# A change to a kernel

A Trainium2 kernel in raw Bass. Each change is traced through the code before it is run; then its result is given, and at the end why.

## The inputs

From the reference program:

~~~python
kernel_name = 'mk_seq_postln_d1_jaxref_r4_8599d7'
~~~

The reference program's inputs, by name, type and shape:

~~~text
L0_attn_x: float32 [8, 1024, 256]
L0_attn_wq: float32 [256, 64]
L0_attn_bq: float32 [64]
L0_attn_wk: float32 [256, 64]
L0_attn_bk: float32 [64]
L0_attn_wv: float32 [256, 64]
L0_attn_bv: float32 [64]
L0_attn_wo: float32 [64, 256]
L0_attn_bo: float32 [256]
L0_ffn_wqkv: float32 [2, 256, 1536]
L0_ffn_q_scale: float32 [2, 64]
L0_ffn_k_scale: float32 [2, 64]
L0_ffn_wo: float32 [2, 512, 256]
L0_ffn_ln_g: float32 [2, 256]
L0_ffn_ln_b: float32 [2, 256]
L0_ffn_w1: float32 [2, 256, 1364]
L0_ffn_b1: float32 [2, 1364]
L0_ffn_w2: float32 [2, 682, 256]
L0_ffn_b2: float32 [2, 256]
~~~

## The kernel

This version passes the check below. Parts that the changes do not touch are left out, as marked.

~~~python
from contextlib import ExitStack
import concourse.bass as bass
from concourse import mybir
ALU = mybir.AluOpType
ACT = mybir.ActivationFunctionType
AX = mybir.AxisListType
F32 = mybir.dt.float32
F32R = mybir.dt.float32r
P = 128
B = 8
S = 1024
NW = S // P
E = 256
KE = E // P
D = 64
H = 8
INNER = H * D
DEPTH = 2
HID = E * 4 * 2 // 3
HF = HID // P
HR = HID - HF * P
W1C = 2 * HF + 1
GR = 64
EPS = 1e-5
NORM_FLOOR = 1e-24
BIG = 3e38
MASK1 = 1e11
MASK2 = 1e24
O_QKV, O_WO = 0, KE * 3 * INNER
O_W1 = O_WO + (INNER // P) * E
O_W2 = O_W1 + KE * W1C * P
NWC = O_W2 + (HF + 1) * E
WCH = DEPTH * NWC // B
TABW = NW * 4 * D
ROWS = S + 1
PB1 = W1C
NPAR = E + 2 * KE + PB1
def post_norm_block(nc, x, wqk, wv, wo0, bqk, bvo, w_all, b2, par, tab_base, tab_scale, masks, cmask, eye, zrow, out):
    x_d = nc.dram_tensor("x_rows", [(DEPTH * B) * ROWS, E], F32).ap()
    mid_d = nc.dram_tensor("mid_rows", [B * ROWS, P], F32).ap()
    wh_d = nc.dram_tensor("w_high", [P, DEPTH * NWC], F32).ap()
    wl_d = nc.dram_tensor("w_low", [P, DEPTH * NWC], F32).ap()
    tab_d = nc.dram_tensor("rope_tables", [P, DEPTH * TABW], F32).ap()
    attention_phase(nc, x, wqk, wv, wo0, bqk, bvo, w_all, tab_base, tab_scale, cmask, eye, zrow,
                    x_d, mid_d, wh_d, wl_d, tab_d)
    layers_phase(nc, b2, par, masks, eye, x_d, mid_d, wh_d, wl_d, tab_d, out)
def need(engine, semaphore, value):
    if not isinstance(value, int) or value > 0:
        engine.wait_ge(semaphore, value)
def three_pass(pe, out, lhs, rhs, start, stop):
    (lh, ll), (rh, rl) = lhs, rhs
    pe.matmul(out, lh, rh, start=start, stop=False)
    pe.matmul(out, lh, rl, start=False, stop=False)
    return pe.matmul(out, ll, rh, start=False, stop=stop)
def attention_phase(nc, x, wqk, wv, wo0, bqk, bvo, w_all, tab_base, tab_scale, cmask, eye, zrow,
                    x_d, mid_d, wh_d, wl_d, tab_d):
    with ExitStack() as ctx:
        def sb(name, shape, dt=F32):
            return ctx.enter_context(nc.sbuf_tensor(name, shape, dt))
        def ps(name, shape):
            return ctx.enter_context(nc.psum_tensor(name, shape, F32))
        def sem(name):
            return ctx.enter_context(nc.semaphore(name))
# ... lines 64 to 97 left out
        py = ps("a_py", [P, 512])
# ... lines 99 to 116 left out
        CONSTS = 16 * (8 + DEPTH)
        def evacs(j):
            return (j + 1 + 3) // 4
        before = [sum(evacs(m) for m in range(j)) for j in range(NW + 1)]
        PER = before[NW]
        @block.sync
        def _(sp):
# ... lines 124 to 136 left out
            def batch(i, parity, more):
                b, nxt = 2 * i + parity, 1 - parity
                if more:
                    need(sp, p_xT, b * (NW // 2))
                    need(sp, s_xbo, b)
                    sp.dma_start(x_nat[:, nxt], x[bass.ds((b + 1) * S, S), :].rearrange("(t p) e -> p t e", p=P))\
                        .then_inc(x_in[nxt], 16)
                need(sp, s_rawl, b)
                sp.dma_start(raw[:], w_all[:, bass.ds(b * WCH, WCH)]).then_inc(raw_in, 16)
                for j in range(NW):
# ... lines 147 to 224 left out
        def _(dve):
# ... lines 226 to 231 left out
            with dve.Fori(0, B // 2) as i:
                for par_ in range(2):
# ... lines 234 to 246 left out
                    def softmax_low(j):
                        nk = j + 1
                        dve.wait_ge(p_s, NW * b + j + 1)
                        dve.memset(took[:, j:j + 1], 0.0)
                        dve.tensor_tensor_reduce(prob[:, j % 2, 0:nk * P], score[j % 2][:, 0:nk * P],
                                                 cm[:, S - nk * P:S], 1.0, BIG, ALU.add, ALU.min,
                                                 low[:, j:j + 1]).then_inc(s_low, 1)
                    def normalise_z(j):
                        dve.wait_ge(s_exp, NW * b + j + 1)
                        dve.reciprocal(rinv[:, j:j + 1], rsum[:, j:j + 1]).then_inc(s_rinv, 1)
                        dve.wait_ge(s_rinv, NW * b + j + 1)
                        dve.wait_ge(p_z, NW * b + j + 1)
                        dve.tensor_scalar(z[:, j % 2, 0:D], pz[:, 0:D], rinv[:, j:j + 1], None, ALU.mult).then_inc(z_done, 1)
                    def turned_z(j):
                        dve.wait_ge(p_zT, NW * b + j + 1)
                        dve.tensor_copy(zT[:, j % 2], py[0:D, 0:P]).then_inc(zT_done, 1)
                    def residual_stats(j):
                        dve.wait_ge(p_y, NW * b + j + 1)
                        dve.wait_ge(s_xbo, b + 1)
                        dve.tensor_tensor(y[:, j % 2], py[:, 0:E], x_bo[:, j], ALU.add).then_inc(y_done, 1)
                        dve.wait_ge(y_done, NW * b + j + 1)
                        dve.bn_stats(stats[:, j], y[:, j % 2])
                        dve.drain()
                        dve.bn_aggr(mv[:, j], stats[:, j]).then_inc(s_mv, 1)
                        dve.wait_ge(s_mv, NW * b + j + 1)
                        dve.tensor_scalar(mv[:, j, 1:2], mv[:, j, 1:2], EPS, None, ALU.add).then_inc(s_ve, 1)
                    def layernorm(j):
                        dve.wait_ge(s_rstd, NW * b + j + 1)
                        dve.wait_ge(x1_out[j % 2], 16 * (NW // 2) * b + 16 * (j // 2))
                        dve.tensor_scalar(x1[:, j % 2], y[:, j % 2], mv[:, j, 0:1], rstd[:, j:j + 1],
                                          ALU.subtract, ALU.mult).then_inc(x1_done, 1)
# ... lines 278 to 325 left out
                    def scores(j):
                        nk = j + 1
                        if j >= 2:
                            pe.wait_ge(s_low, NW * b + j - 1)
                        for c in range(0, nk * P, 512):
                            w = min(512, nk * P - c)
                            ins = pe.matmul(score[j % 2][:, c:c + w], qT[:, j * P:(j + 1) * P], kT[:, c:c + w],
                                            start=True, stop=True)
                        ins.then_inc(p_s, 1)
                    def turn_probs(j):
                        nk = j + 1
                        pe.wait_ge(s_exp, NW * b + j + 1)
                        for n in range(evacs(j)):
                            m = before[j] + n
                            if m >= 2:
                                pe.wait_ge(pT_done, PER * b + m - 1)
                            for c in range(4 * n, min(4 * n + 4, nk)):
                                ins = pe.transpose(turn[m % 2][:, (c - 4 * n) * P:(c - 4 * n + 1) * P],
                                                   prob[:, j % 2, c * P:(c + 1) * P], ident[:])
                            ins.then_inc(p_pT, 1)
                    def values(j):
                        pe.wait_ge(pT_done, PER * b + before[j + 1])
                        if j == 0:
                            pe.wait_ge(v_done, b + 1)
                        else:
                            pe.wait_ge(z_done, NW * b + j)
                        for c in range(j + 1):
                            ins = pe.matmul(pz[:, 0:D], pT[:, j % 2, c, :], v[:, c, :], start=c == 0, stop=c == j)
                        ins.then_inc(p_z, 1)
                    def turn_z(j):
                        pe.wait_ge(z_done, NW * b + j + 1)
                        pe.wait_ge(y_done, NW * b + j)
                        pe.transpose(py[:, 0:P], z[:, j % 2], ident[:]).then_inc(p_zT, 1)
                    def project(j):
                        pe.wait_ge(zT_done, NW * b + j + 1)
                        pe.matmul(py[:, 0:E], zT[:, j % 2], wo_s[:], start=True, stop=True).then_inc(p_y, 1)
# ... lines 362 to 373 left out
class Tile:
    def __init__(self, i, off, layer):
        self.i, self.off, self.layer = i, off, layer
        self.window = off % NW
        self.batch = i + off // NW
        self.first = self.window == 0
    def done(self, per, more=0):
        return per * NW * self.i + per * self.off + more
    def slot(self, ring):
        return self.off % ring
    def uses(self, ring, more=0):
        return NW // ring * self.i + self.off // ring + more
    def is_number(self, n):
        return isinstance(self.i, int) and NW * self.i + self.off == n
TILES = DEPTH * B * NW
LAYER = B * NW
LAG_MAX = 5
class Step:
    def __init__(self, i, w, layer=None):
        self.i, self.w, self.layer = i, w, layer
        self.even = w % 2 == 0
    def tile(self, lag):
        off = self.w - lag
        if isinstance(self.i, int):
            g = NW * self.i + off
            return Tile(self.i, off, g // LAYER) if 0 <= g < TILES else None
        return Tile(self.i, off, self.layer)
def all_steps(engine, step, peel_last=False):
    last = DEPTH * B - (1 if peel_last else 0)
    for w in range(NW):
        step(Step(0, w))
# ... lines 405 to 407 left out
    for w in range(NW):
        step(Step(B, w))
    with engine.Fori(B + 1, last) as i:
        for w in range(NW):
            step(Step(i, w, 1))
    if peel_last:
        for w in range(NW):
            step(Step(last, w))
    for w in range(LAG_MAX):
        step(Step(DEPTH * B, w))
def layers_phase(nc, b2, par, masks, eye, x_d, mid_d, wh_d, wl_d, tab_d, out):
    with ExitStack() as ctx:
        def sb(name, shape, dt=F32):
            return ctx.enter_context(nc.sbuf_tensor(name, shape, dt))
        def ps(name, shape):
            return ctx.enter_context(nc.psum_tensor(name, shape, F32))
        def sem(name):
            return ctx.enter_context(nc.semaphore(name))
# ... lines 426 to 435 left out
        sq = sb("squares", [P, 2 * H, D])
        ss = sb("norms_sq", [P, 2 * H])
        r = sb("inv_norm", [P, 2, 2 * H])
        rt = sb("norm_clipped", [P, 2 * H])
        rope_a, rope_b = sb("rope_cos", [P, 2, H, D]), sb("rope_sin", [P, 2, H, D])
        qn, kn = sb("q_rot", [P, INNER]), sb("k_rot", [P, INNER])
# ... lines 442 to 468 left out
        p_wide = [ps("p_wide0", [P, 512]), ps("p_wide1", [P, 512])]
        p_val = ps("p_values", [P, 512])
        p_mix = ps("p_mixed", [P, 512])
        consts_in = sem("consts_in")
        w_in = {n: sem(f"w_{n}_in") for n in ("qkv", "wo", "w1", "w2")}
        tab_in = sem("tab_in")
        x_in = [sem(f"x_in{n}") for n in range(4)]
        x1_in = [sem(f"x1_in{n}") for n in range(2)]
        mid_out = [sem(f"mid_out{n}") for n in range(2)]
        shifted_in = [sem(f"shifted_in{n}") for n in range(2)]
        x_out = [sem(f"x_out{n}") for n in range(2)]
        out_out = [sem(f"out_out{n}") for n in range(2)]
        pe_qT, pe_kT, pe_xT, pe_oT, pe_hT = (sem(f"pe_{n}_turned") for n in ("q", "k", "x", "o", "h"))
        pe_q, pe_k, pe_v = (sem(f"pe_{n}_product") for n in ("q", "k", "v"))
        pe_s, pe_pT, pe_pv = sem("pe_scores"), sem("pe_p_turned"), sem("pe_values")
        pe_wo, pe_w1, pe_w2 = sem("pe_wo"), sem("pe_w1"), sem("pe_w2")
        act_qT, act_kT, act_xT, act_oT, act_hT = (sem(f"act_{n}T_h") for n in ("q", "k", "x", "o", "h"))
        act_sq = [sem("act_q_squares"), sem("act_k_squares")]
        act_v, act_exp, act_pT = sem("act_v"), sem("act_exp"), sem("act_pT")
        act_gelu, act_gT = sem("act_gelu"), sem("act_gT_h")
        dve_qT, dve_kT, dve_xT, dve_oT, dve_hT = (sem(f"dve_{n}T_l") for n in ("q", "k", "x", "o", "h"))
        dve_least, dve_qr, dve_kr = sem("dve_least"), sem("dve_q_rope"), sem("dve_k_rope")
        dve_ss = [sem("dve_q_norms_sq"), sem("dve_k_norms_sq")]
        dve_rinv, dve_o, dve_mid = sem("dve_rinv"), sem("dve_o"), sem("dve_mid")
        dve_mv, dve_hn, dve_hv = sem("dve_mean_var"), sem("dve_h_norm"), sem("dve_hT")
        dve_gt, dve_gT = sem("dve_gated"), sem("dve_gT_l")
        dve_x, dve_fmv, dve_out = sem("dve_x_new"), sem("dve_f_mean_var"), sem("dve_out")
        pool_half = sem("pool_half")
        pool_ve, pool_rstd, pool_fve, pool_frstd = (sem(f"pool_{n}") for n in ("ve", "rstd", "fve", "frstd"))
        pool_r1, pool_res = sem("pool_residual_part"), sem("pool_residual")
        pool_q, pool_ka, pool_k = (sem(f"pool_{n}") for n in ("q", "k_sum", "k"))
        pool_rt = [sem("pool_q_clip"), sem("pool_k_clip")]
        pool_r = [sem("pool_q_inv_norm"), sem("pool_k_inv_norm")]
        block = ctx.enter_context(nc.Block())
        CONSTS = 16 * (3 + DEPTH)
        w_at = {"qkv": (O_QKV, O_WO), "wo": (O_WO, O_W1), "w1": (O_W1, O_W2), "w2": (O_W2, NWC)}
        def weight(name, chunks):
            a, b = w_at[name]
            return tuple(t[:, a:b].rearrange("p (k n) -> p k n", k=chunks) for t in (wh, wl))
        wqkv, wo, w1, w2 = (weight("qkv", KE), weight("wo", INNER // P), weight("w1", KE), weight("w2", HF + 1))
        def blocks_of(t):
            own = t.slot(2)
            return [own] if t.first else [1 - own, own]
        def key_columns(t):
            own = t.slot(2)
            return slice(own * P, own * P + P) if t.first else slice(0, 2 * P)
        def pair_done(t, per, more=0):
            return per * (NW // 2) * t.i + per * (t.off // 2) + more
        @block.sync
        def _(sp):
            def load_weights(name, layer):
                a, b = w_at[name]
                c = layer * NWC
                sp.dma_start(wh[:, a:b].bitcast(F32), wh_d[:, c + a:c + b]).then_inc(w_in[name], 16)
                sp.dma_start(wl[:, a:b].bitcast(F32), wl_d[:, c + a:c + b]).then_inc(w_in[name], 16)
            def load_tables(layer):
                sp.dma_start(tab[:], tab_d[:, layer * TABW:(layer + 1) * TABW].rearrange(
                    "p (w c d) -> p w c d", w=NW, c=4)).then_inc(tab_in, 16)
            def load_x(t):
                row = t.batch * ROWS + 1 + t.window * P
                n = t.slot(4)
                sp.dma_start(x_sb[:, n, 0:E], x_d[bass.ds(row, P), :]).then_inc(x_in[n], 16)
                sp.dma_start(x_sb[:, n, E:E + P], x_d[bass.ds(row - 1, P), P:E]).then_inc(x_in[n], 16)
# ... lines 532 to 543 left out
            def step(st_):
                if st_.i is not None and isinstance(st_.i, int) and st_.i == B:
                    if st_.w == 0:
                        sp.wait_ge(pe_v, LAYER)
                        load_weights("qkv", 1)
                        sp.wait_ge(dve_qr, LAYER)
                        load_tables(1)
                    if st_.w == 2:
# ... lines 552 to 559 left out
                t = st_.tile(1)
                if t and t.layer == 1:
                    need(sp, pool_res, t.done(1, -1))
                    row = (t.batch - B) * ROWS + 1 + t.window * P
                    sp.dma_start(x1[:, t.slot(2)], x_d[bass.ds(row, P), :]).then_inc(x1_in[t.slot(2)], 16)
                t = st_.tile(3)
                if t:
                    need(sp, mid_out[t.slot(2)], 16 * t.uses(2, 1))
                    prev = Tile(t.i, t.off - 1, t.layer)
                    need(sp, mid_out[prev.slot(2)], 16 * prev.uses(2, 1))
                    row = mid_row(t) - 1
                    sp.dma_start(shifted[:, t.slot(2)], mid_d[bass.ds(row, P), :]).then_inc(shifted_in[t.slot(2)], 16)
                t = st_.tile(5)
# ... lines 573 to 576 left out
                t = st_.tile(2)
# ... lines 578 to 581 left out
                t = st_.tile(-2)
                if t:
                    need(sp, dve_mid, t.done(1, -3))
                    if t.layer == 1:
                        for back in (0, 1):
                            src = Tile(t.i - B, t.off - back, 0)
                            need(sp, x_out[src.slot(2)], 16 * src.uses(2, 1))
                    load_x(t)
                t = st_.tile(5)
# ... lines 591 to 594 left out
            def mid_row(t):
                return (t.batch - t.layer * B) * ROWS + 1 + t.window * P
# ... lines 597 to 602 left out
        def _(pool):
# ... lines 604 to 607 left out
            def step(st_):
                t = st_.tile(5)
# ... lines 610 to 615 left out
                t = st_.tile(3)
                if t:
                    n = t.slot(2)
                    pool.wait_ge(dve_mv, t.done(1, 1))
                    pool.tensor_tensor(ve[:, n:n + 1], mv[:, n, 1:2], eps[:, 0:1], ALU.add).then_inc(pool_ve, 1)
                    pool.wait_ge(pool_ve, t.done(1, 1))
                    pool.tensor_tensor(rstd[:, n:n + 1], ve[:, n:n + 1], half[:, 0:1], ALU.pow).then_inc(pool_rstd, 1)
                t = st_.tile(2)
                if t:
                    pool.wait_ge(dve_mid, t.done(1, 1))
                    need(pool, dve_x, t.done(1, -3))
                    n = t.slot(4)
                    if t.layer == 0:
                        pool.tensor_tensor(res[:, n], mid[:, t.slot(2)], b2_s[:, 0], ALU.add).then_inc(pool_res, 1)
                    else:
                        pool.tensor_tensor(res[:, n], mid[:, t.slot(2)], b2_s[:, 1], ALU.add).then_inc(pool_r1, 1)
                        pool.wait_ge(x1_in[t.slot(2)], 16 * t.uses(2, 1 - LAYER // 2))
                        pool.wait_ge(pool_r1, t.done(1, 1 - LAYER))
                        pool.tensor_tensor(res[:, n], res[:, n], x1[:, t.slot(2)], ALU.add).then_inc(pool_res, 1)
                t = st_.tile(0)
                if t:
                    slot = t.slot(2)
                    def inverse_norms(n):
                        heads = slice(n * H, (n + 1) * H)
                        pool.tensor_scalar(rt[:, heads], ss[:, heads], NORM_FLOOR, None, ALU.max).then_inc(pool_rt[n], 1)
                        pool.wait_ge(pool_rt[n], t.done(1, 1))
                        pool.tensor_tensor(r[:, slot, heads], rt[:, heads], half[:, heads], ALU.pow)\
                            .then_inc(pool_r[n], 1)
                    pool.wait_ge(dve_ss[1], t.done(1, 1))
                    pool.tensor_tensor(rope_a[:, 1], rope_a[:, 1], rope_b[:, 1], ALU.add).then_inc(pool_ka, 1)
                    inverse_norms(1)
                    pool.wait_ge(pool_r[1], t.done(1, 1))
                    pool.wait_ge(pool_ka, t.done(1, 1))
                    need(pool, pe_kT, t.done(1))
                    pool.tensor_tensor(kn[:].rearrange("p (h d) -> p h d", h=H), rope_a[:, 1],
                                       r[:, slot, H:2 * H].unsqueeze(2).to_broadcast([P, H, D]), ALU.mult)\
                        .then_inc(pool_k, 1)
                    pool.wait_ge(dve_ss[0], t.done(1, 1))
                    need(pool, pe_qT, t.done(1))
                    pool.tensor_tensor(qn[:].rearrange("p (h d) -> p h d", h=H), rope_a[:, 0], rope_b[:, 0], ALU.add)\
                        .then_inc(pool_q, 1)
                    inverse_norms(0)
            all_steps(pool, step)
        @block.scalar
        def _(act):
            act.wait_ge(consts_in, CONSTS)
            def step(st_):
                t, u = st_.tile(0), st_.tile(-1)
                def turned_x(u):
                    act.wait_ge(pe_xT, u.done(1, 1))
                    act.activation(xT_h[:], p_mix[:, 0:E].rearrange("p (k t) -> p k t", k=KE), ACT.Copy).then_inc(act_xT, 1)
                if t and t.is_number(0):
                    turned_x(t)
                a = st_.tile(1)
                if a:
                    act.wait_ge(pe_qT, a.done(1, 1))
                    act.activation(qT_h[:], p_turn[0][:].rearrange("p (c t) -> p c t", t=P), ACT.Copy).then_inc(act_qT, 1)
                    act.wait_ge(pe_kT, a.done(1, 1))
                    act.activation(kT_h[:, :, a.slot(2), :], p_turn[1][:].rearrange("p (c t) -> p c t", t=P), ACT.Copy)\
                        .then_inc(act_kT, 1)
                c = st_.tile(2)
                if c:
                    act.wait_ge(pe_oT, c.done(1, 1))
                    act.activation(oT_h[:], p_val[:].rearrange("p (k t) -> p k t", t=P), ACT.Copy).then_inc(act_oT, 1)
                def probabilities(group):
                    cols = key_columns(a)
                    for h in range(4 * group, 4 * group + 4):
                        act.wait_ge(dve_least, a.done(H, h + 1))
                        act.activation(prob[:, h, cols], prob[:, h, cols], ACT.Exp, bias=least[:, h:h + 1],
                                       scale=-1.0, accum_out=rsum[:, h:h + 1]).then_inc(act_exp, 1)
                def squares(n, product):
                    act.wait_ge(product, t.done(1, 1))
                    need(act, dve_ss[n], t.done(1))
                    act.activation(sq[:, n * H:(n + 1) * H], p_wide[1 - n][:].rearrange("p (h d) -> p h d", h=H),
                                   ACT.Square).then_inc(act_sq[n], 1)
                def turned_probs(group):
                    own = blocks_of(a)
                    for n in range(2):
                        act.wait_ge(pe_pT, a.done(4, 2 * group + n + 1))
                        src = p_turn[n][:].rearrange("p (h b t) -> p h b t", h=2, b=2)
                        act.activation(pT[:, group, 2 * n:2 * n + 2, own[0] if a.first else slice(0, 2), :],
                                       src[:, :, own[0] if a.first else slice(0, 2), :], ACT.Copy).then_inc(act_pT, 1)
                if a:
                    probabilities(0)
                if t:
                    squares(1, pe_k)
                if a:
                    probabilities(1)
                    turned_probs(0)
                if t:
                    squares(0, pe_q)
                if a:
                    turned_probs(1)
                f = st_.tile(4)
                if st_.even and f:
                    act.wait_ge(dve_hv, pair_done(f, 1, 1))
                    act.activation(hT_h[:], hv[:], ACT.Copy).then_inc(act_hT, 1)
                if t:
                    act.wait_ge(pe_v, t.done(1, 1))
                    act.activation(v[:, t.slot(4)], p_wide[0][:], ACT.Copy).then_inc(act_v, 1)
                if u and not (st_.even and f):
                    turned_x(u)
                if st_.even and f:
                    def gate(n):
                        act.wait_ge(pe_w1, pair_done(f, HF + 1, n + 1))
                        need(act, dve_gt, pair_done(f, HF + 1, n - 1))
                        bank = p_wide[(n + 1) % 2]
                        col = 2 * KE + HF + n
                        if n < HF:
                            act.activation(gel[:, n % 2], bank[:, 2 * P:4 * P], ACT.Gelu,
                                           bias=par_s[:, f.layer, col:col + 1]).then_inc(act_gelu, 1)
                        else:
                            act.activation(gel[0:HR, n % 2], bank[GR:GR + HR, 0:2 * P], ACT.Gelu,
                                           bias=par_s[GR:GR + HR, f.layer, col:col + 1]).then_inc(act_gelu, 1)
                    def high(n):
                        rows = P if n < HF else HR
                        act.wait_ge(dve_gt, pair_done(f, HF + 1, n + 1))
                        act.activation(gT_h[0:rows, n], gt[0:rows, n % 3], ACT.Copy).then_inc(act_gT, 1)
                    gate(0)
# ... lines 735 to 742 left out
        def _(dve):
            dve.wait_ge(consts_in, CONSTS)
            def step(st_):
                a, t, c, g, e = (st_.tile(n) for n in (1, 0, 2, 3, 5))
                u, f = st_.tile(-1), st_.tile(4)
                def turned_x(u):
                    dve.wait_ge(act_xT, u.done(1, 1))
                    dve.tensor_tensor(xT_l[:], p_mix[:, 0:E].rearrange("p (k t) -> p k t", k=KE),
                                      xT_h[:].bitcast(F32), ALU.subtract).then_inc(dve_xT, 1)
# ... lines 752 to 764 left out
                if e:
# ... lines 766 to 768 left out
                    if e.layer == 0:
                        need(dve, x_out[n], 16 * e.uses(2))
                    elif e.is_number(LAYER) or e.is_number(LAYER + 1):
                        dve.wait_ge(x_out[n], 16 * LAYER // 2)
# ... lines 773 to 778 left out
                    dve.wait_ge(shifted_in[n], 16 * g.uses(2, 1))
                    dve.bn_stats(st[:, n, 0], mid[:, n, 0:P])
                    dve.bn_stats(st[:, n, 1], shifted[:, n])
                final = e and e.layer == 1
                if g or final:
                    dve.drain()
                if g:
                    dve.bn_aggr(mv[:, g.slot(2)], st[:, g.slot(2)]).then_inc(dve_mv, 1)
                if final:
                    dve.bn_aggr(fmv[:, e.slot(2)], fst[:, e.slot(2)]).then_inc(dve_fmv, 1)
                def least_of(group):
                    cols = key_columns(a)
                    dve.wait_ge(pe_s, a.done(2, group + 1))
                    if group == 0:
                        dve.wait_ge(pool_r[0], a.done(1, 1))
                    at = 2 * a.slot(2) + group
                    dve.memset(took[:, at:at + 1], 0.0)
                    for h in range(4 * group, 4 * group + 4):
                        c0 = h % 4 // 2 * 2 * P
                        dve.tensor_tensor_reduce(prob[:, h, cols], p_score[h % 2][:, c0 + cols.start:c0 + cols.stop],
                                                 mask[:, a.slot(2), cols], r[:, a.slot(2), h:h + 1], BIG,
                                                 ALU.add, ALU.min, least[:, h:h + 1]).then_inc(dve_least, 1)
                def rotary(n, raised, last):
                    dve.wait_ge(act_sq[n], t.done(1, 1))
                    need(dve, last, t.done(1))
                    if n == 1 and (t.is_number(0) or t.is_number(LAYER)):
                        dve.wait_ge(tab_in, 16 * (t.layer + 1))
                    bank = p_wide[1 - n]
                    src = bank[:].rearrange("p (h s d) -> p h s d", h=H, s=2)
                    table = tab[:, t.window].rearrange("p c (s d) -> p c s d", s=2)
                    dve.tensor_tensor(rope_a[:, n], bank[:].rearrange("p (h d) -> p h d", h=H),
                                      tab[:, t.window, 2 * n].unsqueeze(1).to_broadcast([P, H, D]), ALU.mult)
                    dst = rope_b[:, n].rearrange("p h (s d) -> p h s d", s=2)
                    for s in range(2):
                        ins = dve.tensor_tensor(dst[:, :, s], src[:, :, 1 - s],
                                                table[:, 2 * n + 1, s].unsqueeze(1).to_broadcast([P, H, D // 2]),
                                                ALU.mult)
                    ins.then_inc(raised, 1)
                    need(dve, pool_r[n], t.done(1))
                    dve.tensor_reduce(ss[:, n * H:(n + 1) * H], sq[:, n * H:(n + 1) * H], AX.X, ALU.add)\
                        .then_inc(dve_ss[n], 1)
                def values(group):
                    if group == 0:
                        dve.wait_ge(act_exp, a.done(H, H))
                        dve.reciprocal(rinv[:], rsum[:]).then_inc(dve_rinv, 1)
                        dve.wait_ge(dve_rinv, a.done(1, 1))
                        need(dve, pe_oT, a.done(1))
                    dve.wait_ge(pe_pv, a.done(2, group + 1))
                    dve.tensor_tensor(o[:, group * 256:(group + 1) * 256].rearrange("p (h d) -> p h d", h=4),
                                      p_val[:, 0:256].rearrange("p (h d) -> p h d", h=4),
                                      rinv[:, 4 * group:4 * group + 4].unsqueeze(2).to_broadcast([P, 4, D]),
                                      ALU.mult).then_inc(dve_o, 1)
                if a:
                    least_of(0)
                if g:
                    n = g.slot(2)
                    dve.wait_ge(pool_rstd, g.done(1, 1))
                    need(dve, pe_hT, g.uses(2))
                    dve.tensor_scalar(hn[:, n, 0:P], mid[:, n, 0:P], mv[:, n, 0:1], rstd[:, n:n + 1],
                                      ALU.subtract, ALU.mult)
                    dve.tensor_scalar(hn[:, n, P:E], shifted[:, n], mv[:, n, 0:1], rstd[:, n:n + 1],
                                      ALU.subtract, ALU.mult).then_inc(dve_hn, 1)
                if e and e.layer == 1:
                    n = e.slot(2)
                    dve.wait_ge(pool_frstd, e.done(1, 1 - LAYER))
                    need(dve, out_out[n], 16 * e.uses(2, -LAYER // 2))
                    dve.tensor_scalar(fo[:, n], xf[:, n], fmv[:, n, 0:1], frstd[:, n:n + 1],
                                      ALU.subtract, ALU.mult).then_inc(dve_out, 1)
                if a:
                    least_of(1)
                if c:
                    n = c.slot(2)
                    dve.wait_ge(pe_wo, c.done(1, 1))
                    need(dve, mid_out[n], 16 * c.uses(2))
                    need(dve, pool_res, c.done(1, -1))
                    dve.tensor_tensor(mid[:, n], p_mix[:, 0:E], x_sb[:, c.slot(4), 0:E], ALU.add).then_inc(dve_mid, 1)
                if t:
                    rotary(1, dve_kr, pool_k)
                    rotary(0, dve_qr, pool_q)
                if a:
                    values(0)
                if st_.even and f:
                    dve.wait_ge(pe_hT, pair_done(f, 1, 1))
                    for k in range(KE):
                        ins = dve.tensor_scalar(hv[:, k], p_mix[:, k * 2 * P:(k + 1) * 2 * P],
                                                par_s[:, f.layer, k:k + 1], par_s[:, f.layer, KE + k:KE + k + 1],
                                                ALU.mult, ALU.add)
                    ins.then_inc(dve_hv, 1)
                    dve.wait_ge(act_hT, pair_done(f, 1, 1))
                    dve.tensor_tensor(hT_l[:], hv[:], hT_h[:].bitcast(F32), ALU.subtract).then_inc(dve_hT, 1)
                elif u:
                    turned_x(u)
                if a:
                    values(1)
                if st_.even and f:
                    def gated(n):
                        rows = P if n < HF else HR
                        col = 2 * KE + (n if n < HF else 2 * HF)
                        dve.wait_ge(act_gelu, pair_done(f, HF + 1, n + 1))
                        need(dve, act_gT, pair_done(f, HF + 1, n - 2))
                        need(dve, dve_gT, pair_done(f, HF + 1, n - 2))
                        dve.scalar_tensor_tensor(gt[0:rows, n % 3], p_wide[(n + 1) % 2][0:rows, 0:2 * P],
                                                 par_s[0:rows, f.layer, col:col + 1], gel[0:rows, n % 2],
                                                 ALU.add, ALU.mult).then_inc(dve_gt, 1)
                    def low(n):
                        rows = P if n < HF else HR
                        dve.wait_ge(act_gT, pair_done(f, HF + 1, n + 1))
                        dve.tensor_tensor(gT_l[0:rows, n], gt[0:rows, n % 3], gT_h[0:rows, n].bitcast(F32),
                                          ALU.subtract).then_inc(dve_gT, 1)
                    gated(0)
                    for n in range(1, HF + 1):
# ... lines 890 to 896 left out
        def _(pe):
            pe.wait_ge(consts_in, CONSTS)
            def step(st_):
                a, t, c, e = (st_.tile(n) for n in (1, 0, 2, 5))
                f = st_.tile(4) if st_.even else None
                u = st_.tile(-1)
                last_mid, last_pair = st_.tile(3), st_.tile(5)
                def mixed_bank_free():
                    if last_mid:
                        pe.wait_ge(dve_mid, last_mid.done(1, 1))
                    elif st_.tile(6):
                        pe.wait_ge(dve_x, st_.tile(6).done(1, 1))
                    if not st_.even and last_pair:
                        pe.wait_ge(dve_hv, pair_done(last_pair, 1, 1))
                def arrived(name, tile):
                    if tile.is_number(0) or tile.is_number(LAYER):
                        pe.wait_ge(w_in[name], 32 * (tile.layer + 1))
                def turn_qk():
                    need(pe, act_pT, a.done(4))
                    for n, (src, ready, raised) in enumerate(((qn, pool_q, pe_qT), (kn, pool_k, pe_kT))):
                        pe.wait_ge(ready, a.done(1, 1))
                        for m in range(H // 2):
                            ins = pe.transpose(p_turn[n][:, m * P:(m + 1) * P], src[:, m * P:(m + 1) * P], ident[:])
                        ins.then_inc(raised, 1)
                def scores(group):
                    if group == 0:
                        pe.wait_ge(dve_qT, a.done(1, 1))
                        pe.wait_ge(dve_kT, a.done(1, 1))
                        need(pe, dve_least, a.done(H))
                    else:
                        pe.wait_ge(dve_least, a.done(H, 4))
                    cols = key_columns(a)
                    for h in range(4 * group, 4 * group + 4):
                        rows, m, c0 = slice(h % 2 * D, (h % 2 + 1) * D), h // 2, h % 4 // 2 * 2 * P
                        kh, kl = (x_[rows, m].rearrange("p b t -> p (b t)")[:, cols] for x_ in (kT_h, kT_l))
                        ins = three_pass(pe, p_score[h % 2][:, c0 + cols.start:c0 + cols.stop],
                                         (qT_h[rows, m], qT_l[rows, m]), (kh, kl), True, True)
                    ins.then_inc(pe_s, 1)
                def turn_probs(group):
                    for n in range(2):
                        pe.wait_ge(act_exp, a.done(H, 4 * group + 2 * n + 2))
                        if group == 1:
                            pe.wait_ge(act_pT, a.done(4, n + 1))
                        for hh in range(2):
                            h = 4 * group + 2 * n + hh
                            for b in blocks_of(a):
                                ins = pe.transpose(p_turn[n][:, (2 * hh + b) * P:(2 * hh + b + 1) * P],
                                                   prob[:, h, b * P:(b + 1) * P], ident[:])
                        ins.then_inc(pe_pT, 1)
                def values(group):
                    if group == 0:
                        pe.wait_ge(act_v, a.done(1, 1))
                        if c:
                            pe.wait_ge(dve_oT, c.done(1, 1))
                    else:
                        pe.wait_ge(dve_o, a.done(2, 1))
                    pe.wait_ge(act_pT, a.done(4, 2 * group + 2))
                    blocks = blocks_of(a)
                    for hh in range(4):
                        h = 4 * group + hh
                        for b in blocks:
                            slot = a.slot(4) if b == a.slot(2) else (a.off - 1) % 4
                            ins = pe.matmul(p_val[:, hh * D:(hh + 1) * D], pT[:, group, hh, b],
                                            v[:, slot, h * D:(h + 1) * D], start=b == blocks[0], stop=b == blocks[-1])
                    ins.then_inc(pe_pv, 1)
                def project(n, bank, raised):
                    for k in range(KE):
                        cols = slice(n * INNER, (n + 1) * INNER)
                        ins = three_pass(pe, bank[:], (xT_h[:, k], xT_l[:, k]), (wqkv[0][:, k, cols], wqkv[1][:, k, cols]),
                                         k == 0, k == KE - 1)
                    ins.then_inc(raised, 1)
                def turn_x(u):
                    n = u.slot(4)
                    pe.wait_ge(x_in[n], 32 * u.uses(4, 1))
                    for k in range(KE):
                        ins = pe.transpose(p_mix[:, k * P:(k + 1) * P], x_sb[:, n, k * E:k * E + P], ident[:])
                    ins.then_inc(pe_xT, 1)
                if t and t.is_number(0):
                    turn_x(t)
                if a:
                    turn_qk()
                if c:
                    pe.wait_ge(dve_o, c.done(2, 2))
                    for m in range(INNER // P):
                        ins = pe.transpose(p_val[:, m * P:(m + 1) * P], o[:, m * P:(m + 1) * P], ident[:])
                    ins.then_inc(pe_oT, 1)
                if e:
                    if t:
                        pe.wait_ge(dve_xT, t.done(1, 1))
                    else:
                        mixed_bank_free()
                    arrived("w2", e)
                    pair = Tile(e.i, e.off - e.slot(2), e.layer)
                    pe.wait_ge(dve_gT, pair_done(pair, HF + 1, HF + 1))
                    c0 = e.slot(2) * P
                    for n in range(HF + 1):
                        rows = P if n < HF else HR
                        ins = three_pass(pe, p_mix[:, 0:E], (gT_h[0:rows, n, c0:c0 + P], gT_l[0:rows, n, c0:c0 + P]),
                                         (w2[0][0:rows, n], w2[1][0:rows, n]), n == 0, n == HF)
                    ins.then_inc(pe_w2, 1)
                if a:
                    scores(0)
                if t:
                    if not e:
                        pe.wait_ge(dve_xT, t.done(1, 1))
                    need(pe, act_v, t.done(1))
                    if not st_.even and last_pair:
                        pe.wait_ge(dve_gt, pair_done(last_pair, HF + 1, HF + 1))
                    arrived("qkv", t)
                    project(1, p_wide[0], pe_k)
                if c:
                    if e:
                        pe.wait_ge(dve_x, e.done(1, 1))
                    pe.wait_ge(dve_oT, c.done(1, 1))
                    arrived("wo", c)
                    for m in range(INNER // P):
                        ins = three_pass(pe, p_mix[:, 0:E], (oT_h[:, m], oT_l[:, m]), (wo[0][:, m], wo[1][:, m]),
                                         m == 0, m == INNER // P - 1)
                    ins.then_inc(pe_wo, 1)
                if a:
                    scores(1)
                    turn_probs(0)
                if t:
                    need(pe, dve_qr, t.done(1))
                    project(0, p_wide[1], pe_q)
                if f:
                    if c:
                        pe.wait_ge(dve_mid, c.done(1, 1))
                    elif e:
                        pe.wait_ge(dve_x, e.done(1, 1))
                    pe.wait_ge(dve_hn, f.done(1, 2))
                    for k in range(KE):
                        for m in range(2):
                            ins = pe.transpose(p_mix[:, (2 * k + m) * P:(2 * k + m + 1) * P],
                                               hn[:, m, k * P:(k + 1) * P], ident[:])
                    ins.then_inc(pe_hT, 1)
                if a:
                    values(0)
                    turn_probs(1)
                if t:
                    pe.wait_ge(dve_kr, t.done(1, 1))
                    project(2, p_wide[0], pe_v)
                if u and not f:
                    if c:
                        pe.wait_ge(dve_mid, c.done(1, 1))
                    elif t:
                        pe.wait_ge(dve_xT, t.done(1, 1))
                    turn_x(u)
                if a:
                    values(1)
                if f:
                    pe.wait_ge(dve_hT, pair_done(f, 1, 1))
                    arrived("w1", f)
                    for n in range(HF + 1):
                        if n == 0 and t:
                            pe.wait_ge(dve_qr, t.done(1, 1))
                        elif n == 1 and t:
                            pe.wait_ge(act_v, t.done(1, 1))
                        elif n >= 2:
                            pe.wait_ge(dve_gt, pair_done(f, HF + 1, n - 1))
                        bank = p_wide[(n + 1) % 2]
                        parts = [(n, 0, P), (HF + n, 2 * P, P)] if n < HF else [(2 * HF, 0, GR + HR)]
                        for chunk, at, width in parts:
                            for k in range(KE):
                                cols = slice(chunk * P, chunk * P + width)
                                ins = three_pass(pe, bank[0:width, at:at + 2 * P],
                                                 (w1[0][:, k, cols], w1[1][:, k, cols]), (hT_h[:, k], hT_l[:, k]),
                                                 k == 0, k == KE - 1)
                        ins.then_inc(pe_w1, 1)
                        if u and n == 1:
                            pe.wait_ge(dve_hv, pair_done(f, 1, 1))
                            turn_x(u)
            all_steps(pe, step, peel_last=True)
def kernel(**inputs):
    import numpy as np
    import concourse.bacc as bacc
    from concourse.bass_utils import run_bass_kernel_spmd
    a = {n.removeprefix("L0_"): np.asarray(v) for n, v in inputs.items()}
    def chunks(w, width=None):
        rows = -(-w.shape[0] // P) * P
        full = np.zeros((rows, w.shape[1]), w.dtype)
        full[:w.shape[0]] = w
        return full.reshape(rows // P, P, w.shape[1]).transpose(1, 0, 2)
    def by_chunk(w):
        tail = np.zeros(w.shape[:-1] + (P,), w.dtype)
        tail[..., 0:HR] = w[..., HF * P:HID]
        tail[..., GR:GR + HR] = w[..., HID + HF * P:]
        return np.concatenate([w[..., 0:HF * P], w[..., HID:HID + HF * P], tail], axis=-1)
# ... lines 1085 to 1098 left out
    angle = np.tile((pos[:, None] * inv_freq[None, :]).astype(f), (1, 2)).astype(np.float64)
    base = ((half_idx + f(0.4 * D)) / f(1.4 * D)).astype(f).astype(np.float64)
    power = ((pos - S // 2) / f(P // 2)).astype(np.float64)
    decay = np.tile(base[None, :] ** power[:, None], (1, 2))
# ... lines 1103 to 1105 left out
    tab_base = tab_base.astype(f).reshape(NW, P, 4 * D).transpose(1, 0, 2)
    i, j = np.arange(P)[:, None], np.arange(P)[None, :]
    own, prev = np.where(j > i, f(MASK2), f(0)), np.where(j < i, f(MASK2), f(0))
    masks = np.stack([np.concatenate([own, prev], 1), np.concatenate([prev, own], 1)], axis=1)
    cmask = np.zeros((P, S), f)
    cmask[:, S - P:] = np.where(j > i, f(MASK1), f(0))
    arrays = {
# ... lines 1113 to 1115 left out
        "wo0": a["attn_wo"],
        "bqk": np.concatenate([a["attn_bq"], a["attn_bk"]])[:, None],
        "bvo": np.concatenate([a["attn_bv"], a["attn_bo"]]),
        "w_all": w_all,
# ... lines 1120 to 1130 left out
    t = {n[3:]: nc.dram_tensor(n, v.shape, F32, kind="ExternalInput").ap() for n, v in arrays.items()}
    out = nc.dram_tensor("out_rows", (B * S, E), F32, kind="ExternalOutput").ap()
# ... lines 1133 to 1136 left out
~~~

## The check

Each version is built for the chip and then run in the instruction-level simulator with its race detector on. The run must end, and the outputs must be finite and agree with the reference within bounds. A version can fail by a data race, a semaphore race, a deadlock, NaN or inf, wrong values, a read of memory that it has not written, or a refusal by the build. The simulator fills memory that was never written with NaN and refuses most reads of bytes that still belong to an earlier tile. The race detector takes semaphore waits and drains, with what follows from them, as order. Queue order serves between TensorE's matmuls and transposes, except in the row-tile case below; on another engine it does not order a compute instruction's write after an earlier compute instruction's read, whatever the distance. It also counts as data races, when nothing orders them, two engines on one PSUM bank and 32-partition quadrant, reads included; two matmuls from different row tiles of one tiling mode into one bank and quadrant; and two Pool instructions in which different Q7 cores both read or both write the same 16 partitions, the cores being counted from each operand's start partition. A wait on an engine's compute instruction covers its earlier compute instructions. Most reads of SBUF or PSUM bytes last written under another tensor's name are refused, padding included.

## Change 1, to the kernel above

~~~diff
--- before.py
+++ after.py
@@ -489,6 +489,7 @@
         dve_qT, dve_kT, dve_xT, dve_oT, dve_hT = (sem(f"dve_{n}T_l") for n in ("q", "k", "x", "o", "h"))
         dve_least, dve_qr, dve_kr = sem("dve_least"), sem("dve_q_rope"), sem("dve_k_rope")
         dve_ss = [sem("dve_q_norms_sq"), sem("dve_k_norms_sq")]
+        dve_rt = [sem("dve_q_clip"), sem("dve_k_clip")]
         dve_rinv, dve_o, dve_mid = sem("dve_rinv"), sem("dve_o"), sem("dve_mid")
         dve_mv, dve_hn, dve_hv = sem("dve_mean_var"), sem("dve_h_norm"), sem("dve_hT")
         dve_gt, dve_gT = sem("dve_gated"), sem("dve_gT_l")
@@ -497,7 +498,6 @@
         pool_ve, pool_rstd, pool_fve, pool_frstd = (sem(f"pool_{n}") for n in ("ve", "rstd", "fve", "frstd"))
         pool_r1, pool_res = sem("pool_residual_part"), sem("pool_residual")
         pool_q, pool_ka, pool_k = (sem(f"pool_{n}") for n in ("q", "k_sum", "k"))
-        pool_rt = [sem("pool_q_clip"), sem("pool_k_clip")]
         pool_r = [sem("pool_q_inv_norm"), sem("pool_k_inv_norm")]
         block = ctx.enter_context(nc.Block())
         CONSTS = 16 * (3 + DEPTH)
@@ -637,11 +637,10 @@
                     slot = t.slot(2)
                     def inverse_norms(n):
                         heads = slice(n * H, (n + 1) * H)
-                        pool.tensor_scalar(rt[:, heads], ss[:, heads], NORM_FLOOR, None, ALU.max).then_inc(pool_rt[n], 1)
-                        pool.wait_ge(pool_rt[n], t.done(1, 1))
+                        pool.wait_ge(dve_rt[n], t.done(1, 1))
                         pool.tensor_tensor(r[:, slot, heads], rt[:, heads], half[:, heads], ALU.pow)\
                             .then_inc(pool_r[n], 1)
-                    pool.wait_ge(dve_ss[1], t.done(1, 1))
+                    pool.wait_ge(dve_kr, t.done(1, 1))
                     pool.tensor_tensor(rope_a[:, 1], rope_a[:, 1], rope_b[:, 1], ALU.add).then_inc(pool_ka, 1)
                     inverse_norms(1)
                     pool.wait_ge(pool_r[1], t.done(1, 1))
@@ -650,7 +649,7 @@
                     pool.tensor_tensor(kn[:].rearrange("p (h d) -> p h d", h=H), rope_a[:, 1],
                                        r[:, slot, H:2 * H].unsqueeze(2).to_broadcast([P, H, D]), ALU.mult)\
                         .then_inc(pool_k, 1)
-                    pool.wait_ge(dve_ss[0], t.done(1, 1))
+                    pool.wait_ge(dve_qr, t.done(1, 1))
                     need(pool, pe_qT, t.done(1))
                     pool.tensor_tensor(qn[:].rearrange("p (h d) -> p h d", h=H), rope_a[:, 0], rope_b[:, 0], ALU.add)\
                         .then_inc(pool_q, 1)
@@ -677,9 +676,9 @@
                 if c:
                     act.wait_ge(pe_oT, c.done(1, 1))
                     act.activation(oT_h[:], p_val[:].rearrange("p (k t) -> p k t", t=P), ACT.Copy).then_inc(act_oT, 1)
-                def probabilities(group):
+                def probabilities(first, last):
                     cols = key_columns(a)
-                    for h in range(4 * group, 4 * group + 4):
+                    for h in range(first, last):
                         act.wait_ge(dve_least, a.done(H, h + 1))
                         act.activation(prob[:, h, cols], prob[:, h, cols], ACT.Exp, bias=least[:, h:h + 1],
                                        scale=-1.0, accum_out=rsum[:, h:h + 1]).then_inc(act_exp, 1)
@@ -696,15 +695,16 @@
                         act.activation(pT[:, group, 2 * n:2 * n + 2, own[0] if a.first else slice(0, 2), :],
                                        src[:, :, own[0] if a.first else slice(0, 2), :], ACT.Copy).then_inc(act_pT, 1)
                 if a:
-                    probabilities(0)
+                    probabilities(0, 4)
                 if t:
                     squares(1, pe_k)
                 if a:
-                    probabilities(1)
                     turned_probs(0)
+                    probabilities(4, 6)
                 if t:
                     squares(0, pe_q)
                 if a:
+                    probabilities(6, 8)
                     turned_probs(1)
                 f = st_.tile(4)
                 if st_.even and f:
@@ -814,9 +814,13 @@
                                                 table[:, 2 * n + 1, s].unsqueeze(1).to_broadcast([P, H, D // 2]),
                                                 ALU.mult)
                     ins.then_inc(raised, 1)
+                def squared_norms(n):
                     need(dve, pool_r[n], t.done(1))
                     dve.tensor_reduce(ss[:, n * H:(n + 1) * H], sq[:, n * H:(n + 1) * H], AX.X, ALU.add)\
                         .then_inc(dve_ss[n], 1)
+                    dve.wait_ge(dve_ss[n], t.done(1, 1))
+                    dve.tensor_scalar(rt[:, n * H:(n + 1) * H], ss[:, n * H:(n + 1) * H], NORM_FLOOR, None, ALU.max)\
+                        .then_inc(dve_rt[n], 1)
                 def values(group):
                     if group == 0:
                         dve.wait_ge(act_exp, a.done(H, H))
@@ -854,9 +858,12 @@
                     dve.tensor_tensor(mid[:, n], p_mix[:, 0:E], x_sb[:, c.slot(4), 0:E], ALU.add).then_inc(dve_mid, 1)
                 if t:
                     rotary(1, dve_kr, pool_k)
+                    squared_norms(1)
                     rotary(0, dve_qr, pool_q)
                 if a:
                     values(0)
+                if t:
+                    squared_norms(0)
                 if st_.even and f:
                     dve.wait_ge(pe_hT, pair_done(f, 1, 1))
                     for k in range(KE):
@@ -987,10 +994,12 @@
                         mixed_bank_free()
                     arrived("w2", e)
                     pair = Tile(e.i, e.off - e.slot(2), e.layer)
-                    pe.wait_ge(dve_gT, pair_done(pair, HF + 1, HF + 1))
+                    pe.wait_ge(dve_gT, pair_done(pair, HF + 1, HF))
                     c0 = e.slot(2) * P
                     for n in range(HF + 1):
                         rows = P if n < HF else HR
+                        if n == HF:
+                            pe.wait_ge(dve_gT, pair_done(pair, HF + 1, HF + 1))
                         ins = three_pass(pe, p_mix[:, 0:E], (gT_h[0:rows, n, c0:c0 + P], gT_l[0:rows, n, c0:c0 + P]),
                                          (w2[0][0:rows, n], w2[1][0:rows, n]), n == 0, n == HF)
                     ins.then_inc(pe_w2, 1)
~~~

### Trace

1. The diff, hunk by hunk.
- Hunks 1 and 2: semaphores `dve_rt[0..1]` added, `pool_rt[0..1]` removed.
- Hunk 3: the Pool clip into `rt` is removed. `inverse_norms` waits `dve_rt[n]`. The k sum waits `dve_kr` in place of `dve_ss[1]`.
- Hunk 4: the `qn` sum waits `dve_qr` in place of `dve_ss[0]`.
- Hunks 5 and 6: the ACT order becomes exp 0-3, `squares(1)`, `turned_probs(0)`, exp 4-5, `squares(0)`, exp 6-7, `turned_probs(1)`. Touches `prob`, `rsum`, `pT`, `p_turn`, `p_wide`, `sq`.
- Hunk 7: `squared_norms(n)` holds the reduce into `ss` and a new DVE clip into `rt`.
- Hunk 8: `squared_norms(1)` sits between the two `rotary` calls, `squared_norms(0)` after `values(0)`.
- Hunk 9: the w2 product waits `dve_gT` in two parts. Touches `gT_h`, `gT_l`, `p_mix`.

Partly left out: `all_steps` and the `step` bodies, among them the DVE writes of `qT_l` and `kT_l` and the order of `gated` and `low`.

Notation: T is the global number of tile `t`, so `t.done(1)` = T and `t.done(1, 1)` = T+1. Tile `a` is T-1.

2. Legality and space. `tensor_scalar` with `ALU.max` on fp32 SBUF [128, 8] slices is an ordinary VectorE instruction with one input starting at partition 0. The semaphore count and the buffers are unchanged. `rt` is written by DVE under its own name before Pool reads it, since Pool waits `dve_rt[n] >= T+1`.

3. `ss` and `rt`.
- Reduce to clip: `dve.wait_ge(dve_ss[n], t.done(1, 1))` orders the read of `ss`. T=0 waits 1, T=70 waits 71, T=127 waits 128, with one increment per tile.
- Is the reduce of tile T ordered after the clip of T-1 read `ss`? `need(dve, pool_r[n], T)` waits for the pow of T-1, which waited `dve_rt[n] >= T`, the completion of that clip. The chain holds.
- The clip of T overwrites `rt`, read by the pow of T-1. The same `need` covers it. At T=0 it is skipped and no earlier reader exists.

4. `sq`. `squared_norms(n)` has no `act_sq` wait of its own, but `rotary(n)` precedes it on DVE with `dve.wait_ge(act_sq[n], T+1)`. Can `squares(0)` of T+1 overwrite `sq[:, 0:8]` before the delayed reduce? `need(act, dve_ss[n], t.done(1))` in that step asks for T+1, which is the reduce of tile T. It cannot.

5. `rope_a`, `rope_b`. Pool now waits `dve_kr >= T+1`, raised by the last of the three products in `rotary(1)`. A wait on a compute instruction covers the engine's earlier compute instructions, so `rope_a[:, 1]` and both halves of `rope_b[:, 1]` are written. The same holds for `dve_qr` and index 0. The rewrite in the next tile is held by `need(dve, last, t.done(1))`, unchanged. The in-place sum into `rope_a[:, 1]` follows DVE's write, which followed `pool_k >= T`, the earlier Pool read.

6. `r`. The old Pool waits on `dve_ss` also ordered the writes of `r`. The pow of tile T writes `r[:, T%2, 0:8]`, last read by `least_of` for tile T-2 during step T-1. The pow waits `dve_rt[0] >= T+1`, a DVE instruction of step T, which covers those reads. `r[:, T%2, 8:16]` was read by the `kn` product of T-2. `rotary(1)` of step T waited `pool_k >= T`, and `dve_rt[1]` follows it. Both halves are ordered.

7. Pool neighbours. All operands start at partition 0, so each core keeps its own 16 partitions. `qn` keeps `need(pool, pe_qT, T)` and `kn` keeps `need(pool, pe_kT, T)`.

8. Can the new ACT order deadlock? Middle step T=10, a=9.
- exp 0-3 need `dve_least` 73..76, from `least_of(0)` after `scores(0)`.
- `squares(1)` needs `pe_k >= 11` and `dve_ss[1] >= 10` from the previous step.
- `turned_probs(0)` needs `pe_pT` 37 and 38. PE reaches `turn_probs(0)` after the wo product, `scores(1)` (`dve_least >= 76`) and `act_exp` 74 and 76. All of these come from exp 0-3 and from the `oT` copy earlier in the ACT step.
- exp 4-5 need `dve_least` 77 and 78. `least_of(1)` waits `pe_s >= 20` and stands before `rotary` on DVE.
- `squares(0)` needs `pe_q >= 11`. `project(0)` follows `turn_probs(0)` and needs only `dve_qr >= 10`.
- exp 6-7 need 79 and 80, already raised.
- DVE: `rotary(0)` waits `act_sq[0] >= 11`, then `values(0)` waits `act_exp >= 80` and `pe_pv >= 19`. PE `values(0)` needs `dve_mid`, `dve_hn` and `act_pT >= 38`, none of them behind DVE `values(0)`.
- PE `turn_probs(1)` needs `act_exp` 78 and 80 and `act_pT` 37 and 38. ACT raises all four before `turned_probs(1)` waits `pe_pT` 39 and 40.

No cycle appears. At T=0 `a` is absent and only the squares run. In the step after T=127, `t` is absent and the exps and copies run alone, with `least_of(0)` waiting `pool_r[0] >= 128`, raised from `squared_norms(0)` of tile 127.

9. Can the later `squared_norms(0)` deadlock? It needs `pool_r[0] >= T` from Pool's previous step. Pool's `inverse_norms(0)` is the last item of its step. Its only DVE consumers are in step T+1. The remaining DVE work of step T (`hv`, `turned_x`, `values(1)`, `gated`) follows the clip in any case. PE `turn_qk` of step T+1 needs `pool_q` and `pool_k`, both raised before that pow.

10. Counting order. `act_exp` still rises with h = 0..7 and `act_pT` with (group, n), so each count names the same instruction as before.

11. PSUM banks under the new ACT order.
- `p_turn[n]`: the ACT copy waits `pe_pT`. The group 1 transposes wait `act_pT >= a.done(4, n+1)`, and `turn_qk` waits `a.done(4)`.
- `p_wide[0]`: `squares(1)`, then `rotary(1)` by `act_sq[1]`, then `project(2)` by `dve_kr`.
- `p_wide[1]`: `squares(0)`, then `rotary(0)`, then the w1 product by `dve_qr`.
- `pT[:, 0]` is now written earlier in the step. Its last reader is PE `values(0)` of the previous step, and the wait on `pe_pT` is on a later PE instruction, which covers it.
- exp for heads 4-7 rewrites `prob` and `rsum` behind `dve_least`, which is later on DVE than the previous `reciprocal` of `rsum`.

12. The split w2 wait. HID = 682, HF = 5, HR = 42, so `dve_gT` rises six times per pair. For pair number p the first wait is 6p+5 (5 for p=0, 383 for p=63) and the second is 6p+6. Does 6p+5 cover chunks 0..4? The unchanged `need(dve, dve_gT, pair_done(f, HF + 1, n - 2))` for the ring `gt[n % 3]` treats count k+1 as `low(k)`, so 6p+5 is `low(4)`. `low(n)` waits `act_gT >= 6p+n+1`, which covers `gT_h[n]`. Chunk 5 is read only after 6p+6. The pause inside the accumulation group admits no other matmul into `p_mix`. Did the old wait also guard the bank? On odd steps, wherever in the even step DVE ran `turned_x(u)`, the `p_mix` write is held by `pe.wait_ge(dve_xT, t.done(1, 1))`, or by `mixed_bank_free()` when `t` is absent. Later PE instructions still stand behind 6p+6.

13. Weighing. No fault was found: every weakened wait is replaced by a chain of semaphore waits, and the arithmetic is the same clip and pow. The riskiest new access is DVE's write of `rt` against Pool's earlier pow, closed by `need(dve, pool_r[n], t.done(1))`. Next is Pool's read of `rope_a` and `rope_b`, closed by the waits on `dve_kr` and `dve_qr`. The forecast is that the version passes.

Verdict before the run: it passes the check (chance of passing: 88 in 100).

### Result

The version passed the check.

## Why change 1 passed

A near version failed with a data race:

~~~text
PsumBankConflict: PSUM bank conflict (core 0): DVE READ(p_wide0) and the earlier Activation READ(p_wide0) both use PSUM bank 4, partitions 0-31, and nothing orders them: the earlier instruction is Activation instruction #220 and engine DVE is only synchronized with Activation instructions through #219.
Prior Instruction I-3921 : ACT Activation wait:S[pe_k_product]>=1 out=[dt.float32@squares_set+512:[[1024, 128], [1, 512]]] in=[dt.float32@p_wide0_set:[[512, 128], [1, 512]], 0, 1, 0] func=ActivationFunctionType.Square  update:S[act_k_squares]++1
[cut]
~~~

From that version to this one (the hunks that bear on the fault; 5 others are left out):

~~~diff
--- before.py
+++ after.py
@@ -798,6 +799,6 @@
                                                  mask[:, a.slot(2), cols], r[:, a.slot(2), h:h + 1], BIG,
                                                  ALU.add, ALU.min, least[:, h:h + 1]).then_inc(dve_least, 1)
-                def rotary(n, product, raised, last):
-                    dve.wait_ge(product, t.done(1, 1))
+                def rotary(n, raised, last):
+                    dve.wait_ge(act_sq[n], t.done(1, 1))
                     need(dve, last, t.done(1))
                     if n == 1 and (t.is_number(0) or t.is_number(LAYER)):
@@ -815,5 +816,4 @@
                     ins.then_inc(raised, 1)
                 def squared_norms(n):
-                    dve.wait_ge(act_sq[n], t.done(1, 1))
                     need(dve, pool_r[n], t.done(1))
                     dve.tensor_reduce(ss[:, n * H:(n + 1) * H], sq[:, n * H:(n + 1) * H], AX.X, ALU.add)\
@@ -858,7 +858,7 @@
                     dve.tensor_tensor(mid[:, n], p_mix[:, 0:E], x_sb[:, c.slot(4), 0:E], ALU.add).then_inc(dve_mid, 1)
                 if t:
-                    rotary(1, pe_k, dve_kr, pool_k)
+                    rotary(1, dve_kr, pool_k)
                     squared_norms(1)
-                    rotary(0, pe_q, dve_qr, pool_q)
+                    rotary(0, dve_qr, pool_q)
                 if a:
                     values(0)
~~~

The easiest place to break is `p_wide[1 - n]`, which ScalarE reads in `squares(n)` and VectorE reads in `rotary(n)` after the same projection. The rule, from the Trainium skill, "PSUM — Partial Sum Buffer", is that two engines on one bank and 32-partition quadrant collide, reads against reads included. The message agrees: "DVE READ(p_wide0) and the earlier Activation READ(p_wide0) both use PSUM bank 4".

The change moves the reduce of `sq` into `squared_norms`, which makes the `act_sq` wait look as if it belonged there. The near version did move it: `rotary` began with `dve.wait_ge(product, t.done(1, 1))` and was called as `rotary(1, pe_k, dve_kr, pool_k)`. Both engines then started from `pe_k_product >= 1`, the wait printed on I-3921, the Square of tile 0. The printed part does not name the DVE instruction; it is likely the first product into `rope_a[:, 1]`.

This version keeps `dve.wait_ge(act_sq[n], t.done(1, 1))` at the head of `rotary`. The DVE reads follow the Square, the later reduce of `sq` stands behind the same wait, and `dve_kr` and `dve_qr` carry that order to TensorE's next writes of the two banks.

The new DVE write of `rt` is held by `need(dve, pool_r[n], t.done(1))`. A chip run: not run.

The trace in hindsight. No step's conclusion was found false, but one sentence of step 8 is wrong: it has `dve_least >= 76` come from exp 0-3 or the `oT` copy, while VectorE raises it in `least_of(0)`, ahead of those exps. Step 11 decided it: it followed `p_wide[0]` from `squares(1)` to `rotary(1)` by `act_sq[1]`, the order the near version lost; step 4 used the same wait for `sq`. Step 13 ranked the write of `rt` as riskiest and did not name that bank. Step 12 rested on left-out lines: the order of `gated` and `low` was inferred from the ring wait, and the place of `turned_x(u)` on even steps was left open. Step 8 did not see the DVE writes behind `dve_qT`, `dve_kT`, `dve_oT` and `dve_x`. The pass settles these for the simulator.

To carry over. When a function is split and its waits are redistributed, list every access each wait orders, not only the data it announces.
